# Loading the first two experts' weights straight into their split buffers during the last image, with the SBUF layout, table timing and waits rearranged to suit

A Trainium2 kernel in raw Bass, reviewed for correctness before it was run.

## The reference

~~~python
import numpy as np
import jax
import jax.numpy as jnp
def _softmax(x, axis=-1):
    return jax.nn.softmax(x, axis=axis)
def _gelu(x):
    return jax.nn.gelu(x, approximate=True)
def _silu(x):
    return jax.nn.silu(x)
def _sigmoid(x):
    return jax.nn.sigmoid(x)
def _layernorm(x, axis=-1, eps=1e-05):
    m = jnp.mean(x, axis=axis, keepdims=True)
    v = jnp.var(x, axis=axis, keepdims=True)
    return (x - m) / jnp.sqrt(v + eps)
def _scatter_add(tgt, idx, src, axis=0):
    return tgt.at[idx].add(src)
def _segment_sum(src, seg, n):
    return jax.ops.segment_sum(src, seg, n)
kernel_name = 'mk_conv_attn_hybrid_d2_conv_nchw512_r2_9337fd'
def setup_inputs(seed: int=0):
    np.random.seed(seed)
    _w = jnp.asarray
    def _rec_inputs():
        import jax
        import jax.numpy as jnp
        _gk = jax.random.key(seed)
        x = 7.22e-05 + 1 * jax.random.normal(jax.random.fold_in(_gk, 1), (4, 256, 32, 32), jnp.float32)
        return x
    x = _rec_inputs()
    def _L0_conv_setup():
        import jax, jax.numpy as jnp
        import numpy as np
        NUM_GROUPS = 32
        EPS = 1e-05
        def _group_norm(x, weight, bias):
            b, c, h, w = x.shape
            xg = x.reshape(b, NUM_GROUPS, c // NUM_GROUPS, h, w)
            mean = jnp.mean(xg, axis=(2, 3, 4), keepdims=True)
            var = jnp.var(xg, axis=(2, 3, 4), keepdims=True)
            xg = (xg - mean) * jax.lax.rsqrt(var + EPS)
            xn = xg.reshape(b, c, h, w)
            return xn * weight[None, :, None, None] + bias[None, :, None, None]
        key = jax.random.key(seed)
        ks = jax.random.split(key, 4)
        C = 256
        x = jax.random.normal(ks[0], (4, C, 32, 32), dtype=jnp.float32)
        gn_weight = jnp.ones((C,), jnp.float32)
        gn_bias = jnp.zeros((C,), jnp.float32)
        qkv_w = jax.random.normal(ks[1], (3 * C, C), dtype=jnp.float32) / np.sqrt(C)
        qkv_b = jnp.zeros((3 * C,), jnp.float32)
        out_w = jax.random.normal(ks[2], (C, C), dtype=jnp.float32) / np.sqrt(C)
        out_b = jnp.zeros((C,), jnp.float32)
        return {'x': x, 'gn_weight': gn_weight, 'gn_bias': gn_bias, 'qkv_w': qkv_w, 'qkv_b': qkv_b, 'out_w': out_w, 'out_b': out_b}
    _L0_conv_all = _L0_conv_setup()
    _L0_conv_in = {k: v for k, v in _L0_conv_all.items() if k in ('gn_weight', 'gn_bias', 'qkv_w', 'qkv_b', 'out_w', 'out_b')}
    del _L0_conv_all
    def _L1_attn_setup():
        import jax, jax.numpy as jnp
        import numpy as np
        D = 256
        def _resmlp(x, W1, W2):
            return x + jax.nn.silu(x @ W1) @ W2
        key = jax.random.key(seed)
        ks = jax.random.split(key, 12)
        s = 1.0 / np.sqrt(D)
        mk = lambda k: jax.random.normal(k, (D, D), dtype=jnp.float32) * s
        return {'x': jax.random.normal(ks[0], (4, 2048, D), dtype=jnp.float32), 'qW1': mk(ks[1]), 'qW2': mk(ks[2]), 'kW1': mk(ks[3]), 'kW2': mk(ks[4]), 'vW1': mk(ks[5]), 'vW2': mk(ks[6]), 'aWq': mk(ks[7]), 'aWk': mk(ks[8]), 'aWv': mk(ks[9]), 'Wout': mk(ks[10])}
    _L1_attn_all = _L1_attn_setup()
    _L1_attn_in = {k: v for k, v in _L1_attn_all.items() if k in ('qW1', 'qW2', 'kW1', 'kW2', 'vW1', 'vW2', 'aWq', 'aWk', 'aWv', 'Wout')}
    del _L1_attn_all
    def _L1_ffn_setup():
        import jax, jax.numpy as jnp
        import numpy as np
        NUM_EXPERTS = 8
        TOP_K = 2
        LN_EPS = 1e-05
        def _layernorm(x, g, b):
            mu = jnp.mean(x, axis=-1, keepdims=True)
            var = jnp.mean(jnp.square(x - mu), axis=-1, keepdims=True)
            return (x - mu) * jax.lax.rsqrt(var + LN_EPS) * g + b
        key = jax.random.key(seed)
        ks = jax.random.split(key, 8)
        B, S, D, F, E = (8, 2048, 256, 1024, NUM_EXPERTS)
        return {'x': jax.random.normal(ks[0], (B, S, D), dtype=jnp.float32), 'gate_w': jax.random.normal(ks[1], (D, E), dtype=jnp.float32) * 0.02, 'w1': jax.random.normal(ks[2], (E, D, F), dtype=jnp.float32) * 0.02, 'b1': jnp.zeros((E, F), dtype=jnp.float32), 'w2': jax.random.normal(ks[3], (E, F, D), dtype=jnp.float32) * 0.02, 'b2': jnp.zeros((E, D), dtype=jnp.float32), 'ln_g': jnp.ones((D,), dtype=jnp.float32), 'ln_b': jnp.zeros((D,), dtype=jnp.float32)}
    _L1_ffn_all = _L1_ffn_setup()
    _L1_ffn_in = {k: v for k, v in _L1_ffn_all.items() if k in ('gate_w', 'w1', 'b1', 'w2', 'b2', 'ln_g', 'ln_b')}
    del _L1_ffn_all
    return {'x': x, 'L0_conv_gn_weight': _L0_conv_in['gn_weight'], 'L0_conv_gn_bias': _L0_conv_in['gn_bias'], 'L0_conv_qkv_w': _L0_conv_in['qkv_w'], 'L0_conv_qkv_b': _L0_conv_in['qkv_b'], 'L0_conv_out_w': _L0_conv_in['out_w'], 'L0_conv_out_b': _L0_conv_in['out_b'], 'L1_attn_qW1': _L1_attn_in['qW1'], 'L1_attn_qW2': _L1_attn_in['qW2'], 'L1_attn_kW1': _L1_attn_in['kW1'], 'L1_attn_kW2': _L1_attn_in['kW2'], 'L1_attn_vW1': _L1_attn_in['vW1'], 'L1_attn_vW2': _L1_attn_in['vW2'], 'L1_attn_aWq': _L1_attn_in['aWq'], 'L1_attn_aWk': _L1_attn_in['aWk'], 'L1_attn_aWv': _L1_attn_in['aWv'], 'L1_attn_Wout': _L1_attn_in['Wout'], 'L1_ffn_gate_w': _L1_ffn_in['gate_w'], 'L1_ffn_w1': _L1_ffn_in['w1'], 'L1_ffn_b1': _L1_ffn_in['b1'], 'L1_ffn_w2': _L1_ffn_in['w2'], 'L1_ffn_b2': _L1_ffn_in['b2'], 'L1_ffn_ln_g': _L1_ffn_in['ln_g'], 'L1_ffn_ln_b': _L1_ffn_in['ln_b']}
def reference(x, L0_conv_gn_weight, L0_conv_gn_bias, L0_conv_qkv_w, L0_conv_qkv_b, L0_conv_out_w, L0_conv_out_b, L1_attn_qW1, L1_attn_qW2, L1_attn_kW1, L1_attn_kW2, L1_attn_vW1, L1_attn_vW2, L1_attn_aWq, L1_attn_aWk, L1_attn_aWv, L1_attn_Wout, L1_ffn_gate_w, L1_ffn_w1, L1_ffn_b1, L1_ffn_w2, L1_ffn_b2, L1_ffn_ln_g, L1_ffn_ln_b):
    import jax
    import jax.numpy as jnp
    def _L0_conv_ref(x, gn_weight, gn_bias, qkv_w, qkv_b, out_w, out_b):
        import jax, jax.numpy as jnp
        import numpy as np
        NUM_GROUPS = 32
        EPS = 1e-05
        def _group_norm(x, weight, bias):
            b, c, h, w = x.shape
            xg = x.reshape(b, NUM_GROUPS, c // NUM_GROUPS, h, w)
            mean = jnp.mean(xg, axis=(2, 3, 4), keepdims=True)
            var = jnp.var(xg, axis=(2, 3, 4), keepdims=True)
            xg = (xg - mean) * jax.lax.rsqrt(var + EPS)
            xn = xg.reshape(b, c, h, w)
            return xn * weight[None, :, None, None] + bias[None, :, None, None]
        b, c, h, w = x.shape
        xn = _group_norm(x, gn_weight, gn_bias)
        qkv = jnp.einsum('bchw,oc->bohw', xn, qkv_w) + qkv_b[None, :, None, None]
        q, k, v = jnp.split(qkv, 3, axis=1)
        q = q.transpose(0, 2, 3, 1).reshape(b, h * w, c)
        k = k.reshape(b, c, h * w)
        v = v.transpose(0, 2, 3, 1).reshape(b, h * w, c)
        scores = jnp.einsum('bic,bcj->bij', q, k) * c ** (-0.5)
        attn = jax.nn.softmax(scores, axis=-1)
        out = jnp.einsum('bij,bjc->bic', attn, v)
        out = out.reshape(b, h, w, c).transpose(0, 3, 1, 2)
        out = jnp.einsum('bchw,oc->bohw', out, out_w) + out_b[None, :, None, None]
        return out + xn
    def _L1_attn_ref(x, qW1, qW2, kW1, kW2, vW1, vW2, aWq, aWk, aWv, Wout):
        import jax, jax.numpy as jnp
        import numpy as np
        D = 256
        def _resmlp(x, W1, W2):
            return x + jax.nn.silu(x @ W1) @ W2
        q = _resmlp(x, qW1, qW2) @ aWq
        k = _resmlp(x, kW1, kW2) @ aWk
        v = _resmlp(x, vW1, vW2) @ aWv
        attn = jnp.einsum('bqd,bkd->bqk', q, k)
        attn = jax.nn.softmax(attn, axis=1)
        out = jnp.einsum('bqk,bkd->bqd', attn, v)
        return out @ Wout
    def _L1_ffn_ref(x, gate_w, w1, b1, w2, b2, ln_g, ln_b):
        import jax, jax.numpy as jnp
        import numpy as np
        NUM_EXPERTS = 8
        TOP_K = 2
        LN_EPS = 1e-05
        def _layernorm(x, g, b):
            mu = jnp.mean(x, axis=-1, keepdims=True)
            var = jnp.mean(jnp.square(x - mu), axis=-1, keepdims=True)
            return (x - mu) * jax.lax.rsqrt(var + LN_EPS) * g + b
        B, S, D = x.shape
        E = gate_w.shape[1]
        x_norm = _layernorm(x, ln_g, ln_b)
        xf = x_norm.reshape(B * S, D)
        logits = xf @ gate_w
        probs = jax.nn.softmax(logits, axis=-1)
        dispatch_w, expert_idx = jax.lax.top_k(probs, TOP_K)
        combine = jnp.sum(jax.nn.one_hot(expert_idx, E, dtype=xf.dtype) * dispatch_w[..., None], axis=1)
        out = jnp.zeros_like(xf)
        for e in range(E):
            h = jax.nn.gelu(xf @ w1[e] + b1[e], approximate=False)
            y = h @ w2[e] + b2[e]
            out = out + combine[:, e:e + 1] * y
        return x + out.reshape(B, S, D)
    def _gn(v, G=32, eps=1e-05):
        B_, C_, H_, W_ = v.shape
        g = v.reshape(B_, G, C_ // G, H_, W_)
        m = jnp.mean(g, axis=(2, 3, 4), keepdims=True)
        s = jnp.var(g, axis=(2, 3, 4), keepdims=True)
        return ((g - m) / jnp.sqrt(s + eps)).reshape(v.shape)
    def _ln_c(v, eps=1e-06):
        m = jnp.mean(v, axis=1, keepdims=True)
        s = jnp.var(v, axis=1, keepdims=True)
        return (v - m) / jnp.sqrt(s + eps)
    def _ln_t(v, eps=1e-05):
        m = jnp.mean(v, axis=-1, keepdims=True)
        s = jnp.var(v, axis=-1, keepdims=True)
        return (v - m) / jnp.sqrt(s + eps)
    def _to_tokens(v):
        B_, C_, H_, W_ = v.shape
        return v.reshape(B_, C_, H_ * W_).transpose(0, 2, 1)
    def _from_tokens(t, like):
        B_, C_, H_, W_ = like.shape
        return t.transpose(0, 2, 1).reshape(B_, C_, H_, W_)
    x = _L0_conv_ref(x, L0_conv_gn_weight, L0_conv_gn_bias, L0_conv_qkv_w, L0_conv_qkv_b, L0_conv_out_w, L0_conv_out_b)
    t = _to_tokens(x)
    t = t + _L1_attn_ref(_ln_t(t), L1_attn_qW1, L1_attn_qW2, L1_attn_kW1, L1_attn_kW2, L1_attn_vW1, L1_attn_vW2, L1_attn_aWq, L1_attn_aWk, L1_attn_aWv, L1_attn_Wout)
    t = t + _L1_ffn_ref(_ln_t(t), L1_ffn_gate_w, L1_ffn_w1, L1_ffn_b1, L1_ffn_w2, L1_ffn_b2, L1_ffn_ln_g, L1_ffn_ln_b)
    x = _from_tokens(t, x)
    return x
_drawn_inputs = setup_inputs
def setup_inputs(seed=0):
    import zlib
    import numpy as np
    out = dict(_drawn_inputs(seed))
    spreads = {'L0_conv_gn_weight': (1.0, 0.2),
     'L0_conv_gn_bias': (0.0, 0.1),
     'L0_conv_qkv_b': (0.0, 0.1),
     'L0_conv_out_b': (0.0, 0.1),
     'L1_ffn_b1': (0.0, 0.8),
     'L1_ffn_b2': (0.0, 0.787),
     'L1_ffn_ln_g': (1.0, 0.6),
     'L1_ffn_ln_b': (0.0, 0.8)}
    factors = {'L1_ffn_gate_w': 4.202, 'L1_ffn_w1': 5.065, 'L1_ffn_w2': 4.727}
    for name, (base, spread) in spreads.items():
        noise = np.random.default_rng([zlib.crc32(name.encode()), seed]).standard_normal(out[name].shape)
        drawn = base * np.exp(spread * noise) if base else spread * noise
        out[name] = jnp.asarray(drawn.astype(out[name].dtype))
    for name, factor in factors.items():
        out[name] = (out[name] * factor).astype(out[name].dtype)
    return out
~~~

## The kernel before

This version passed the check below.

Parts that the change does not touch are left out, as marked.

~~~python
from contextlib import ExitStack
import concourse.bass as bass
from concourse import mybir
P = 128
ALU = mybir.AluOpType
ACT = mybir.ActivationFunctionType
AXX = mybir.AxisListType.X
F32 = mybir.dt.float32
F32R = mybir.dt.float32r
I32 = mybir.dt.int32
PASSES = ((0, 0), (0, 1), (1, 0))
Q1, K1, V1, AQ, AK, SQ, VO, VA, QA, KA, VB = range(11)
DIRECT = 5
def at(turn, per_turn, n):
    return turn * per_turn + n
def hybrid_block_kernel(nc, x, q_w, k_w, v_w, oT, q_b, v_b, out_b, gn, W1, W2T, a_qk, a_vT, Wout,
                        gate_w, w1, b1, w2, b2, ln_g, ln_b, out):
    B, C, T = x.shape
    KC = C // P
    NT = T // P
    HALF = 512
    NH = T // HALF
    TOK = B * T
    TILES = TOK // P
    E = gate_w.shape[1]
    FF = w1.shape[2]
    FC = FF // P
    GROUP = C // 32
    STEP = 256
    SUB = STEP // P
    STEPS = TOK * 2 // STEP + E
    PAIRS = STEPS // 2
    GN_EPS = LN_EPS = 1e-5
    SKIP = 2 * TOK
    CAP = TOK + STEP
    ROW = C + 16
    WEIGHT, NUMBER = C, C + E
    PAD = E * CAP
    A_STEPS = 12
    B_STEPS = STEPS - A_STEPS
    LOOP_AT = A_STEPS // 2
# ... lines 42 to 45 left out
    acc_d = nc.dram_tensor("acc_rows", (TOK, C), F32, kind="Internal").ap()
    sorted_d = nc.dram_tensor("sorted_rows", (PAD + STEP, ROW), F32, kind="Internal").ap()
# ... lines 48 to 51 left out
    with ctx:
        def psum(name, cols):
            return ctx.enter_context(nc.psum_tensor(name, [P, cols], F32))
        def sem(name):
            return ctx.enter_context(nc.semaphore(name))
        def sb(name, shape, dt=F32, scope=ctx):
            return scope.enter_context(nc.sbuf_tensor(name, shape, dt))
# ... lines 59 to 178 left out
        tl_mv = bs("tl_mv", [P, NT, 2])
        tl_nm = bs("tl_nm", [P, NT])
        tl_eps = bs("tl_eps", [P, 2, NT])
        tl_r = bs("tl_r", [P, 2, NT])
        tl_nb = bs("tl_nb", [P, 2, NT])
        tl_s = bs("tl_s", [P, NT])
        old_b = bs("old_b", [P, E])
        old_steps = bs("old_steps", [P, 1], I32)
        batch_scope.close()
        ex_scope = ExitStack()
        def es(name, shape, dt=F32):
            return sb(name, shape, dt, ex_scope)
        es("to_64", [P, 16])
        def halves(name, shape):
            return [es(f"{name}{i}", shape, F32R) for i in range(2)]
        w1s, w2s = [halves("w1s0", [P, KC, FF])], [halves("w2s0", [P, FC, C])]
        w1r = es("w1r", [P, 2, KC * FF])
        w2r = es("w2r", [P, 2, FC * C])
        w1s.append(halves("w1s1", [P, KC, FF]))
        w2s.append(halves("w2s1", [P, FC, C]))
        y_w = es("y_w", [P, 2, SUB, C])
        es("past_tok", [P, 2048 - 16])
        h32 = es("h32", [P, 4, STEP])
        y_b = es("y_b", [P, SUB, C])
        es("past_y", [P, 16])
        es("past_prob", [P, 512 - 16 + 64])
        hs = [es(f"hs{i}", [P, FC, STEP], F32R) for i in range(2)]
        G, G_OLD = TILES // 4, (TILES - NT) // 4
        rows = es("rows", [P, G, 4, C])
        es("past_tail", [P, NT * ROW + NT * C + 4096 - G * 4 * C])
        xt = [[es(f"xt{n}{i}", [P, KC, STEP], F32R) for i in range(2)] for n in range(2)]
        xg = es("xg", [P, 2, SUB, ROW])
        b1t = es("b1t", [P, 2, FC])
        b2t = es("b2t", [P, 2, C])
        es("past_us", [P, 4096 - 2048 - 2 * SUB * ROW - 2 * FC - 2 * C])
        pad_row = es("pad_row", [P, ROW])
        ex_scope.close()
        cols_out = sb("cols_out", [P, G, KC, HALF], F32, ex_scope)
        ex_scope.close()
        S = {}
        def signal(name):
# ... lines 220 to 320 left out
        R = (parts("u", 0, 0) + parts("u", 1, 0) + parts("p", 0, 0) + parts("p", 1, 0)
# ... lines 322 to 324 left out
        RG = len(R)
        R_DVE = [sum(k != "v" for k, *_ in R[:g + 1]) for g in range(RG)]
        RD = R_DVE[-1]
        R_BANKS = (4, 5, 6, 7)
        TN_AT = 5
        H1_AT = 8
        GATE_AT = 10
        GATE_MM = {13 + n: range(2 * n, 2 * n + 2) for n in range(NT // 2)}
        GATE_READ = 17
        PE_GN = {14: 0, 18: 1}
        DVE_GN = {10: 0, 15: 1, 18: 2, 19: 3}
        GN_BANK = 1
        RANK_AT = 21
        RANK_BANK = 3
        CNT = NT * E
        EARLY = {4: (0, 1), 5: (2, 3), 6: (4, 5), 7: (6, 7)}
        W_AT = {0: (0,), 1: (1,), 3: (2,), 4: (3,), 5: (4,), 6: (5,), 7: (6, 7)}
        STATS_AT = {(0, 1): 0, (0, 3): 1}
        NORMAL_AT = {(0, 6): 0, (1, 1): 1}
        AFFINE_AT = {(1, 1): (0, 0), (1, 2): (0, 1), (1, 5): (1, 0), (1, 6): (1, 1)}
        TURN_AT = {(1, 5): 0, (2, 0): 1, (2, 3): 2, (2, 6): 3}
        COLUMNS_AT = {(2, 0): 0, (2, 3): 1, (2, 6): 2, (3, 1): 3}
        GATE_TILES_AT = {(3, 2): (0, 1), (3, 3): (2, 3), (3, 4): (4, 5), (3, 5): (6, 7)}
        READ_AT = (3, 7)
        TOPS_AT = {(4, 0): (0, 1, 2), (4, 1): (3, 4, 5), (4, 2): (6, 7)}
        CHOOSE_AT = (4, 3)
        RANKS_AT = (4, 5)
        EXP_AT = (4, 7)
        SLOTS_AT = (5, 0)
        WEIGH_AT = (5, 1)
        TABLE_AT = {(5, 2): 0, (5, 4): 1, (5, 6): 2, (9, 2): 3}
        ROWS_AT = {5: (0,), 6: (1, 2, 3), 7: (4, 5), 8: (6, 7)}
        STREAM_AT = {(4, 0): 0, (4, 2): 1, (5, 1): 2, (5, 5): 3, (6, 1): 4, (6, 5): 5, (7, 1): 6, (7, 5): 7}
        PADS_AT = {6: (0, 1), 7: (2, 3, 4), 9: (5, 6, 7, 8)}
        ROWS_OUT_AT = 8
        OUT_FIRST = 3
        FOLDS = (SQ, VO, VA, QA, KA, VB)
        FOLD_BANK = (4, 5, 4, 5, 6, 7)
        FOLD_AT = (1, 2, 5, 6, 7, 8)
        HI_AT = (3, 4, 6, 7, 8, 9)
        block = ctx.enter_context(nc.Block())
        PJ = 8
# ... lines 367 to 372 left out
        A_IN = 8 * 16
        B_IN = 14 * 16
        @block.sync
        def _(sp):
# ... lines 377 to 395 left out
            for k in range(KC):
                sp.dma_start(gate_sb[:, k, :], gate_w[k * P:(k + 1) * P, :]).then_inc(wb_in, 16)
            def image(b, first, last):
                if not last:
                    sp.wait_ge(av_mm, at(b, NT, NT))
                    sp.sem_inc(sp_held, 1)
                    sp.dma_start(xn[:, :, :], x_d[b + 1] if isinstance(b, int) else
                                 x_d[bass.ds(b + 1, 1)].rearrange("b p k t -> (b p) k t")
                                 ).then_inc(x_in, 16)
            def rows_of(b):
                sp.wait_ge(r_ready, at(b, NT, NT))
                sp.sem_inc(sp_held, 1)
                sp.dma_start(acc_t[:, bass.ds(b * NT, NT), :], r_out[:, :, :]).then_inc(tok_out, 16)
            image(0, True, False)
            with sp.Fori(1, B - 1) as b:
                rows_of(b - 1)
                image(b, False, False)
            rows_of(B - 2)
            sp.wait_ge(r_mm, B * RG)
            sp.wait_ge(tab_a, 1)
            def weights(n, e):
                sp.dma_start(w1r[:, n, :].rearrange("p (k f) -> p k f", k=KC),
                             w1_d[bass.ds(e, 1)].rearrange("e p k f -> (e p) k f")).then_inc(w1_in[n], 16)
                sp.dma_start(w2r[:, n, :].rearrange("p (f c) -> p f c", f=FC),
                             w2_d[bass.ds(e, 1)].rearrange("e p f c -> (e p) f c")).then_inc(w2_in[n], 16)
            def no_weights(n, u):
                sp.wait_ge(w1_in[n], at(u, 16, 0))
                sp.sem_inc(w1_in[n], 16)
                sp.wait_ge(w2_in[n], at(u, 16, 0))
                sp.sem_inc(w2_in[n], 16)
            def biases(n, e):
                sp.dma_start(b1t[:, n, :], b1[bass.ds(e, 1)].rearrange("e p f -> (e p) f")
                             ).then_inc(b_in[n], 16)
                sp.dma_start(b2t[:, n, :], b2[bass.ds(e, 1), :].to_broadcast((P, C))).then_inc(b_in[n], 16)
            def gather(s, n, first):
                if not first:
                    sp.wait_ge(xt_mm, at(s, 1, -1))
                    sp.sem_inc(sp_held, 1)
                    sp.wait_ge(noted, at(s, 2, -2))
                    sp.sem_inc(sp_held, 1)
                row = sp.value_load(row_of[0:1, bass.ds(s, 1)], min_val=0, max_val=PAD)
                sp.dma_start(xg[:, n, :, :], sorted_d[bass.ds(row, STEP), :].rearrange("(h p) c -> p h c", p=P)
                             ).then_inc(g_in[n], 16)
            def expert(s):
                return sp.value_load(expert_of[0:1, bass.ds(s, 1)], min_val=0, max_val=E - 1)
            def load_weights(s, n, u):
                sp.wait_ge(ws_act, at(s, 8, -8))
                sp.sem_inc(sp_held, 1)
                sp.wait_ge(ws_dve, at(s, 8, -8))
                sp.sem_inc(sp_held, 1)
                with sp.If(sp.value_load(fresh[0:1, bass.ds(s, 1)], min_val=0, max_val=1) == 1):
                    weights(n, expert(s))
                with sp.Else():
                    no_weights(n, u)
            def load_biases(s, n):
                sp.wait_ge(h_act, at(s, FC, -FC))
                sp.sem_inc(sp_held, 1)
                sp.wait_ge(y_dve, at(s, 1, -1))
                sp.sem_inc(sp_held, 1)
                biases(n, expert(s))
            weights(0, expert(0))
            biases(0, expert(0))
            sp.wait_ge(rows_free, B)
            gather(0, 0, True)
            gather(1, 1, True)
            weights(1, expert(1))
            biases(1, expert(1))
            def steps(i):
                for n in range(2):
                    s = i * 2 + n
                    unrolled = isinstance(i, int)
                    if unrolled and s == A_STEPS - 2:
                        sp.wait_ge(tab_b, 1)
                    load_weights(s + 2, n, i + 1)
                    if unrolled and s == A_STEPS - 2:
                        sp.wait_ge(pad_in, (E + 1) * 16)
                        sp.wait_ge(rows_in, B * NT * 2 * 16)
                    gather(s + 2, n, False)
                    if not (unrolled and s == 0):
                        load_biases(s + 1, 1 - n)
                    if unrolled:
                        if s in PADS_AT:
# ... lines 478 to 521 left out
        def _(pool):
# ... lines 523 to 558 left out
            def send_rows(b, tiles):
# ... lines 560 to 562 left out
                for t in tiles:
                    for k in range(2):
                        g.indirect_dma_start(out=sorted_d, out_offset=bass.IndirectOffsetOnAxis(
                            ap=slot_i[:, k, t:t + 1], axis=0), in_=xf[:, t, :], in_offset=None,
                            bounds_check=PAD - 1, oob_is_err=True).then_inc(rows_in, 16)
            def image(b, first, last):
                if not first:
                    tail_scales(b - 1, 0)
# ... lines 571 to 617 left out
            def note_step(s, n, u):
# ... lines 619 to 624 left out
                g.tensor_copy(now_w[:, n, :].unsqueeze(2),
                              xg[:, n, :, bass.ds(e + WEIGHT, 1)]).then_inc(noted, 1)
            def scatter(s, n):
                pool.wait_ge(noted, at(s, 2, 2))
                pool.wait_ge(y_act, at(s, 1, 1))
                pool.sem_inc(y_free, 1)
                for h in range(SUB):
                    g.indirect_dma_start(out=acc_d, out_offset=bass.IndirectOffsetOnAxis(
                        ap=now_s[:, n, h:h + 1], axis=0), in_=y_w[:, n, h, :], in_offset=None,
                        bounds_check=TOK - 1, oob_is_err=False, compute_op=ALU.add).then_inc(added, 16)
            def steps(i):
                for n in range(2):
# ... lines 637 to 660 left out
        def _(act):
# ... lines 662 to 666 left out
            def folded_hi(n):
                act.wait_ge(w_fold, FOLD_AT[n])
                if FOLDS[n] == VA:
                    a.copy(raw_vo[:, :], bank(FOLD_BANK[n])).then_inc(vo_ready, 1)
                a.copy(flat_h[:, FOLDS[n], :], bank(FOLD_BANK[n])).then_inc(w_hi, 1)
            def norm_hi(b, k):
                act.wait_ge(xn_done, at(b, KC, k + 1))
                a.copy(xs[0][:, k, :], xn[:, k, :]).then_inc(xn_hi, 1)
            def stream(b, j):
                if j % 4 == 0:
# ... lines 677 to 696 left out
            def image(b, first, last):
# ... lines 698 to 715 left out
                def hi1(i):
                    w(pt_mm, NT, i + 1)
                    if i >= 2:
                        w(av_mm, NT, i - 1)
                    a.copy(pr[0][:, i % 2, :], bank(4, count=2)).then_inc(pt_hi, 1)
                def hi_tn(h):
                    w(tn_mm, 2, h + 1)
# ... lines 723 to 731 left out
                if first:
                    act.wait_ge(wb_in, B_IN)
                    a.copy(flat_h[:, 0:DIRECT, :], raw[:, 4:4 + DIRECT, :]).then_inc(w_hi, 1)
                else:
                    for j in range(4):
# ... lines 737 to 760 left out
                def hi2(i):
                    w(p2_exp, NT, i + 1)
                    if i >= 2:
                        w(av2_mm, NT, i - 1)
                    a.copy(pr[0][:, i % 2, :], prob[:, i % 2, :]).then_inc(p2_hi, 1)
                n_u = 0
                for gi, (kind, o, n, m) in enumerate(R):
# ... lines 768 to 775 left out
                    elif kind == "p":
                        a.copy((qs, ks)[o][0][:, m, n * HALF:(n + 1) * HALF], src).then_inc(r_act, 1)
                    else:
                        a.copy(v32[:, 2 * n:2 * n + 2, :].rearrange("p j c -> p (j c)"), src).then_inc(r_act, 1)
                    if gi == RG - 3:
                        exp2(0)
                        hi2(0)
                    if not first and gi == RG - 4:
                        route_exp(b - 1)
                    if gi == TN_AT - 1:
                        hi_tn(1)
                    if not first and gi in (GATE_AT, GATE_AT + 1):
                        gate_columns(b - 1, gi - GATE_AT)
                for i in range(NT):
                    if i > 0:
                        exp2(i)
                        hi2(i)
                    if not last and i in (2, 3):
                        norm_hi(b + 1, i - 2)
                    if last:
                        for piece in EARLY.get(i, ()):
                            w_piece(0, 0, 0, piece)
            def w_piece(s, n, u, f):
                first = isinstance(s, int) and s < 2
                if f % 4 == 0:
                    act.wait_ge((w1_in, w2_in)[f // 4][n], at(u, 16, 16))
                    if not first:
                        act.wait_ge((h_mm, y_mm)[f // 4], at(s, FC, -FC))
                c = slice(f % 4 * 512, (f % 4 + 1) * 512)
                hi = (w1s, w2s)[f // 4][n][0][:, :, :].rearrange("p a b -> p (a b)")
                a.copy(hi[:, c], (w1r, w2r)[f // 4][:, n, c]).then_inc(ws_act, 1)
            for k in range(KC):
                norm_hi(0, k)
            folded_hi(0)
            folded_hi(1)
            image(0, True, False)
            with act.Fori(1, B - 1) as b:
                image(b, False, False)
            image(B - 1, False, True)
            def x_hi(s, n):
                act.wait_ge(xt_mm, at(s, 1, 1))
                at_bank = 0 if isinstance(s, int) and s == 0 else 6
                a.copy(xt[n][0][:, :, :].rearrange("p k t -> p (k t)"), bank(at_bank)).then_inc(xt_hi, 1)
            def columns(q):
                h, k = divmod(q, KC)
                act.wait_ge(xf_mm, 2 * (B - 1) + q + 1)
                a.copy(xfT[:, k, h * HALF:(h + 1) * HALF], bank(7)).then_inc(xf_col, 1)
            x_hi(0, 0)
            def on(s, f):
                if (s, f) in NORMAL_AT:
                    normal(B - 1, NORMAL_AT[s, f])
                if (s, f) in STREAM_AT:
                    stream(B - 1, STREAM_AT[s, f])
                if (s, f) in COLUMNS_AT:
                    columns(COLUMNS_AT[s, f])
                if (s, f) == EXP_AT:
                    route_exp(B - 1)
            def fresh_at(s):
                return act.value_load(fresh[0:1, bass.ds(s, 1)], min_val=0, max_val=1) == 1
            def steps(i):
                for n in range(2):
                    s = i * 2 + n
                    act.wait_ge(b_in[n], at(i, 32, 32))
                    if isinstance(i, int):
                        chunks(i, n, True)
                    else:
                        with act.If(fresh_at(s + 1)):
                            chunks(i, n, True)
                        with act.Else():
                            act.wait_ge(ws_act, at(s, 8, 8))
                            act.sem_inc(ws_act, 8)
                            chunks(i, n, False)
            def chunks(i, n, split):
                s = i * 2 + n
                new = isinstance(i, int) and i == 0
                for f in range(FC):
                    gi = n * FC + f
                    act.wait_ge(h_mm, at(i, 2 * FC, gi + 1))
                    if not (new and gi < 4):
                        act.wait_ge(h_lo, at(i, 2 * FC, gi - 3))
                    a.activation(h32[:, gi % 4, :], bank(gi % 4, STEP), ACT.Gelu,
                                 bias=b1t[:, n, f:f + 1]).then_inc(h_act, 1)
                    if split:
                        w_piece(s + 1, 1 - n, (i if n == 0 else i + 1), f)
                    if f == 2:
                        x_hi(s + 1, 1 - n)
# ... lines 862 to 882 left out
            for gi in range(G):
                act.wait_ge(o_mm, gi + 1)
                a.copy(cols_out[:, gi, 0, :], bank(2 * (gi % 2))).then_inc(o_act, 1)
        @block.vector
        def _(dve):
# ... lines 888 to 905 left out
            def folded_lo(n):
                dve.wait_ge(w_hi, HI_AT[n])
                v.tensor_tensor(flat_l[:, FOLDS[n], :], bank(FOLD_BANK[n]), flat_h[:, FOLDS[n], :].bitcast(F32),
                                ALU.subtract).then_inc(w_lo, 1)
            def group_stats(b, at_bank, part):
                def w(s, per, n):
# ... lines 912 to 944 left out
            def group_lo(b, k):
                dve.wait_ge(xn_hi, at(b, KC, k + 1))
                v.tensor_tensor(xs[1][:, k, :], xn[:, k, :], xs[0][:, k, :].bitcast(F32),
                                ALU.subtract).then_inc(xn_lo, 1)
            def tail_add(b, h):
                dve.wait_ge(av2_mm, at(b, NT, NT))
# ... lines 951 to 994 left out
            def choose(b):
                settle()
                step(v.tensor_copy(top_f[:, :, :], top_i[:, :, 0:2].rearrange("p t k -> p k t")))
                v.tensor_tensor(shifted[:, :, :], logits[:, :, :], wide(top8[:, :, 0]),
                                ALU.subtract).then_inc(shift_done, 1)
                settle()
                step(v.tensor_tensor(is_top[:, :, :, :].rearrange("p k t e -> p (k t) e"),
# ... lines 1002 to 1055 left out
            SHIFT = STEP.bit_length() - 1
            def table_a1():
                step(v.tensor_single_scalar(blocks_i[:, :], cnt_i[:, :], SHIFT, ALU.logical_shift_right))
                step(v.tensor_scalar(pad_at[:, :], cnt_i[:, :], STEP - 1, None, ALU.add))
# ... lines 1060 to 1070 left out
                step_experts(step_a, ends_a, 0, A_STEPS)
            def table_a2():
                n = slice(0, A_STEPS)
                step(v.scalar_tensor_tensor(coef[:, :], starts[:, :], -float(STEP), expert_row[:, :],
# ... lines 1075 to 1160 left out
            def image(b, first, last):
                def w(s, per, n):
                    dve.wait_ge(s, at(b, per, n))
                def project_lo(gi):
                    w(pj_hi, PJ, gi + 1)
                    if gi < 4:
                        n, m = gi // 2, gi % 2
                        c = slice(n * HALF, (n + 1) * HALF)
                        v.scalar_tensor_tensor(qs[1][:, m, c], bank(gi), s_bias[:, m:m + 1],
                                               qs[0][:, m, c].bitcast(F32),
                                               ALU.add, ALU.subtract).then_inc(pj_lo, 1)
                    else:
                        j = gi - 4
                        v.tensor_tensor(vs[1][:, 2 * j:2 * j + 2, :].rearrange("p j c -> p (j c)"),
                                        bank(gi),
                                        vs[0][:, 2 * j:2 * j + 2, :].rearrange("p j c -> p (j c)").bitcast(F32),
                                        ALU.subtract).then_inc(pj_lo, 1)
                def max1(i):
                    w(s_mm, NT, i + 1)
                    v.tensor_reduce(neg_max[:, i:i + 1], bank(2 * (i % 2), count=2), AXX, ALU.max,
                                    negate=True).then_inc(s_max, 1)
                def lo1(i):
                    w(pt_hi, NT, i + 1)
                    v.tensor_tensor(pr[1][:, i % 2, :], bank(4, count=2), pr[0][:, i % 2, :].bitcast(F32),
                                    ALU.subtract).then_inc(pt_lo, 1)
                    step(v.reciprocal(row_inv[:, i:i + 1], row_sum[:, i:i + 1]))
                def out1(i):
# ... lines 1188 to 1199 left out
                def norm1(i):
                    w(ln_out, NT, i + 1)
                    v.tensor_scalar(tn[:, i, :], tok[:, i, :], ln_mv[:, i, 0:1], ln_r[:, i:i + 1],
                                    ALU.subtract, ALU.mult).then_inc(tn_tok, 1)
                def lo_tn(h):
                    w(tn_hi, 2, h + 1)
                    c = slice(h * HALF, (h + 1) * HALF)
                    v.tensor_tensor(xs[1][:, :, c], bank(2 * h, count=2).rearrange("p (k t) -> p k t", k=KC),
                                    xs[0][:, :, c].bitcast(F32), ALU.subtract).then_inc(tn_lo, 1)
                project_lo(0)
                project_lo(1)
# ... lines 1211 to 1225 left out
                if first:
                    dve.wait_ge(w_hi, 5)
                    v.tensor_tensor(flat_l[:, 0:DIRECT, :], raw[:, 4:4 + DIRECT, :],
                                    flat_h[:, 0:DIRECT, :].bitcast(F32), ALU.subtract).then_inc(w_lo, 1)
                    for n in range(2, len(FOLDS)):
                        folded_lo(n)
# ... lines 1232 to 1253 left out
                for gi, (kind, o, n, m) in enumerate(R):
# ... lines 1255 to 1257 left out
                    if kind == "u":
# ... lines 1259 to 1261 left out
                        v.tensor_tensor(dst[1][:, m, c], prob[:, n_u % 2, 0:HALF], dst[0][:, m, c].bitcast(F32),
                                        ALU.subtract).then_inc(r_dve, 1)
                        n_u += 1
                    elif kind == "p":
                        v.tensor_tensor((qs, ks)[o][1][:, m, c], bank(R_BANKS[gi % 4]),
                                        (qs, ks)[o][0][:, m, c].bitcast(F32), ALU.subtract).then_inc(r_dve, 1)
                    if not first and gi == 2:
                        affine(b - 1, 1, 1)
                    if gi == TN_AT - 1:
                        lo_tn(1)
                    if not last and gi in DVE_GN:
                        group_stats(b + 1, GN_BANK, DVE_GN[gi])
                    if not first:
                        if gi == GATE_READ:
                            gate_read(b - 1)
                            tops(range(0, 4))
                        if gi == GATE_READ + 1:
                            tops(range(4, NT))
                        if gi == GATE_READ + 2:
                            choose(b - 1)
                        if gi == RANK_AT + 1:
                            slots(b - 1, RANK_BANK, 0)
                        if gi == RANK_AT + 2:
                            weigh(b - 1)
                settle()
                v.memset(spare[:, :], 0.0).then_inc(u_read, 1)
                def max2(i):
                    w(s2_mm, NT, i + 1)
                    v.tensor_reduce(neg_max[:, i:i + 1], bank(2 * (i % 2), count=2), AXX, ALU.max,
                                    negate=True).then_inc(s2_max, 1)
                def lo2(i):
                    w(p2_hi, NT, i + 1)
                    v.tensor_tensor(pr[1][:, i % 2, :], prob[:, i % 2, :], pr[0][:, i % 2, :].bitcast(F32),
                                    ALU.subtract).then_inc(p2_lo, 1)
                def values2(i):
                    w(p2_exp, NT, i + 1)
                    if i >= 2:
                        w(av2_mm, NT, i - 1)
                    step(v.reciprocal(row_inv[:, i:i + 1], row_sum[:, i:i + 1]))
                    settle()
                    step(v.tensor_scalar(vk[0][:, i % 2, :], v32[:, i, :], row_inv[:, i:i + 1], None, ALU.mult))
                    settle()
                    v.scalar_tensor_tensor(vk[1][:, i % 2, :], v32[:, i, :], row_inv[:, i:i + 1],
                                           vk[0][:, i % 2, :].bitcast(F32), ALU.mult,
                                           ALU.subtract).then_inc(v2_done, 1)
                max2(0)
                w(r_act, RG, RG - 3)
                values2(0)
                lo2(0)
                max2(1)
                for i in range(NT):
                    if i > 0:
                        w(r_act, RG, RG - 3 + i // 2)
                        values2(i)
                        lo2(i)
                    if i + 2 < NT:
                        max2(i + 2)
                    if last:
                        if i == 0:
                            table_a1()
                        if i == 1:
                            table_a2()
                        for piece in EARLY.get(i, ()):
                            w_piece(0, 0, 0, piece)
                    if not last:
                        if i in (1, 2):
                            group_apply(b + 1, i - 1)
                        if i in (3, 4):
                            group_lo(b + 1, i - 3)
            def w_piece(s, n, u, f):
                dve.wait_ge(ws_act, at(s, 8, f + 1))
                c = slice(f % 4 * 512, (f % 4 + 1) * 512)
                hi, lo = [a[:, :, :].rearrange("p a b -> p (a b)") for a in (w1s, w2s)[f // 4][n]]
                v.tensor_tensor(lo[:, c], (w1r, w2r)[f // 4][:, n, c], hi[:, c].bitcast(F32),
                                ALU.subtract).then_inc(ws_dve, 1)
            for part in range(3):
                group_stats(0, 3, part)
            dve.wait_ge(wa_in, A_IN)
            group_stats(0, 3, 3)
            for k in range(KC):
                group_apply(0, k)
            bias_columns()
            for k in range(KC):
                group_lo(0, k)
            folded_lo(0)
# ... lines 1347 to 1362 left out
            def x_lo(s, n):
                dve.wait_ge(xt_hi, at(s, 1, 1))
                at_bank = 0 if isinstance(s, int) and s == 0 else 6
                v.tensor_tensor(xt[n][1][:, :, :].rearrange("p k t -> p (k t)"), bank(at_bank),
                                xt[n][0][:, :, :].rearrange("p k t -> p (k t)").bitcast(F32),
                                ALU.subtract).then_inc(xt_lo, 1)
            def y_bias(s, n, first):
                dve.wait_ge(y_mm, at(s, FC, FC))
                if not first:
                    dve.wait_ge(y_act, at(s, 1, 0))
# ... lines 1373 to 1388 left out
                if (s, f) == CHOOSE_AT:
                    choose(B - 1)
                if (s, f) == SLOTS_AT:
                    slots(B - 1, 7, 0)
                if (s, f) == WEIGH_AT:
                    weigh(B - 1)
                if (s, f) in TABLE_AT:
                    (table_b1, table_b2, table_b3, table_old)[TABLE_AT[s, f]]()
            def fresh_at(s):
                return dve.value_load(fresh[0:1, bass.ds(s, 1)], min_val=0, max_val=1) == 1
            def steps(i):
                for n in range(2):
                    s = i * 2 + n
                    dve.wait_ge(b_in[n], at(i, 32, 32))
                    if isinstance(i, int) and s == 0:
                        chunks(i, n, True)
                    else:
                        saved = count[0]
                        with dve.If(fresh_at(s + 1)):
                            chunks(i, n, True)
                        count[0] = saved
                        with dve.Else():
                            dve.wait_ge(ws_dve, at(s, 8, 8))
                            dve.sem_inc(ws_dve, 8)
                            chunks(i, n, False)
            def chunks(i, n, split):
                s = i * 2 + n
                new = isinstance(i, int) and i == 0
                for f in range(FC):
                    gi = n * FC + f
                    dve.wait_ge(h_act, at(i, 2 * FC, gi + 1))
                    if not (new and n == 0):
                        dve.wait_ge(y_mm, at(i, 2 * FC, gi + 1 - FC))
                    v.tensor_copy(hs[0][:, f, :], h32[:, gi % 4, :]).then_inc(h_hi, 1)
                    dve.wait_ge(h_hi, at(i, 2 * FC, gi + 1))
                    v.tensor_tensor(hs[1][:, f, :], h32[:, gi % 4, :], hs[0][:, f, :].bitcast(F32),
                                    ALU.subtract).then_inc(h_lo, 1)
                    if f == 1 and not (new and n == 0):
                        y_bias(s - 1, 1 - n, new)
# ... lines 1428 to 1447 left out
        def _(pe):
            t = nc.tensor
            def three(out, left, right, first=True, last=True, **more):
                for n, (l, r) in enumerate(PASSES):
                    ins = t.matmul(out, left[l], right[r], start=first and n == 0, stop=last and n == 2, **more)
# ... lines 1453 to 1463 left out
            def group_average(b, at_bank, part):
                pe.wait_ge(gn_stat, at(b, 2, part + 1))
                if part == 0:
                    t.matmul(bank(at_bank)[:, 0:2 * KC], same_group[:, :],
                             gn_mv[:, :, :].rearrange("p k s -> p (k s)"),
                             start=True, stop=True).then_inc(gn_mm, 1)
                else:
                    t.matmul(bank(at_bank)[:, 8:8 + KC], same_group[:, :], gn_d2[:, :],
                             start=True, stop=True).then_inc(gn_mm, 1)
            def gate_turn(b):
                for h in range(2):
# ... lines 1475 to 1489 left out
            def ranks(b, at_bank, c):
# ... lines 1491 to 1499 left out
                t.matmul(out[:, c + CNT:c + CNT + E], ones[:, :], enew[:, :],
                         start=True, stop=True).then_inc(rank_mm, 1)
            def project(b, gi):
                out = bank(gi)
# ... lines 1504 to 1514 left out
                ins.then_inc(pj_mm, 1)
            def image(b, first, last):
                def w(s, per, n):
                    pe.wait_ge(s, at(b, per, n))
# ... lines 1519 to 1704 left out
            def first_product(i, s, n, f, new):
# ... lines 1706 to 1708 left out
                if f == 0:
                    pe.wait_ge(ws_dve, at(s, 8, 4))
                if not (new and gi < 4):
                    pe.wait_ge(h_act, at(i, 2 * FC, gi - 3))
                for k in range(KC):
                    ins = three(bank(gi % 4, STEP), [a[:, k, f * P:(f + 1) * P] for a in w1s[n % 2]],
                                [a[:, k, :] for a in xt[n % 2]], k == 0, k == KC - 1)
                ins.then_inc(h_mm, 1)
            def second_product(i, s, n, f, new):
                gi = n * FC + f
                pe.wait_ge(h_lo, at(i, 2 * FC, gi + 1))
                if f % 2 == 0:
                    pe.wait_ge(ws_dve, at(s, 8, 5 + f // 2))
                if f == 0:
                    if new:
# ... lines 1724 to 1726 left out
                for h in range(SUB):
                    ins = three(bank(4 + n)[:, h * C:(h + 1) * C], [a[:, f, h * P:(h + 1) * P] for a in hs],
                                [a[:, f, :] for a in w2s[n]], f == 0 and h == 0, f == FC - 1,
                                skip_group_check=True)
                ins.then_inc(y_mm, 1)
            def turn_q(q):
                h, k = divmod(q, KC)
# ... lines 1734 to 1754 left out
            AHEAD = 3
# ... lines 1756 to 1773 left out
            with pe.Fori(LOOP_AT, PAIRS) as i:
                with is_live(pe, i):
                    steps(i)
            pe.wait_ge(h_act, at(final_step(pe), FC, FC))
            for gi in range(G):
                pe.wait_ge(r_in[gi], 16)
# ... lines 1780 to 1787 left out
CONSTANTS = 7
R_CONSTANTS = 19
OWN_IMAGE = 117
def kernel(**inputs):
# ... lines 1792 to 1796 left out
    B, C, H, W = x.shape
    def chunks(v):
        return v.reshape(-1, P).T
    qkv_w, qkv_b = a["L0_conv_qkv_w"], a["L0_conv_qkv_b"]
    E, F = a["L1_ffn_b1"].shape
# ... lines 1802 to 1818 left out
    for name, v in args.items():
        v = np.ascontiguousarray(v)
        arrays[f"in_{name}"] = v
        aps[name] = nc.dram_tensor(f"in_{name}", v.shape, mybir.dt.from_np(v.dtype), kind="ExternalInput").ap()
    aps["out"] = nc.dram_tensor("out_tokens", (B, C, H * W), F32, kind="ExternalOutput").ap()
# ... lines 1824 to 1827 left out
~~~

## The change

The weights of expert steps 0 and 1 are loaded by DMA directly into the memory of their low halves. ScalarE then copies out the high half and VectorE subtracts in place, so both steps are split while the last image's second attention still runs. Step 0 therefore no longer has to split step 1's weights. The raw staging buffers `w1r` and `w2r` move behind the four split buffers and are first filled for step 2, after the last score matmul. The first routing table is computed earlier so that the loads can start sooner.

~~~diff
--- before.py
+++ after.py
@@ -190,13 +190,20 @@
             return sb(name, shape, dt, ex_scope)
         es("to_64", [P, 16])
         def halves(name, shape):
             return [es(f"{name}{i}", shape, F32R) for i in range(2)]
-        w1s, w2s = [halves("w1s0", [P, KC, FF])], [halves("w2s0", [P, FC, C])]
+        here = ExitStack()
+        in_lo = []
+        for n in range(4):
+            sb(f"past_hi{n}", [P, KC * FF], F32, here)
+            in_lo.append(sb(f"in_lo{n}", [P, KC * FF], F32, here))
+        here.close()
+        w1s, w2s = [], []
+        for n in range(2):
+            w1s.append(halves(f"w1s{n}", [P, KC, FF]))
+            w2s.append(halves(f"w2s{n}", [P, FC, C]))
         w1r = es("w1r", [P, 2, KC * FF])
         w2r = es("w2r", [P, 2, FC * C])
-        w1s.append(halves("w1s1", [P, KC, FF]))
-        w2s.append(halves("w2s1", [P, FC, C]))
         y_w = es("y_w", [P, 2, SUB, C])
         es("past_tok", [P, 2048 - 16])
         h32 = es("h32", [P, 4, STEP])
         y_b = es("y_b", [P, SUB, C])
@@ -336,9 +343,9 @@
         GN_BANK = 1
         RANK_AT = 21
         RANK_BANK = 3
         CNT = NT * E
-        EARLY = {4: (0, 1), 5: (2, 3), 6: (4, 5), 7: (6, 7)}
+        EARLY = {1: (0, 1), 2: (2, 3), 3: (4, 5, 6), 4: (7, 8), 5: (9, 10), 6: (11, 12, 13), 7: (14, 15)}
         W_AT = {0: (0,), 1: (1,), 3: (2,), 4: (3,), 5: (4,), 6: (5,), 7: (6, 7)}
         STATS_AT = {(0, 1): 0, (0, 3): 1}
         NORMAL_AT = {(0, 6): 0, (1, 1): 1}
         AFFINE_AT = {(1, 1): (0, 0), (1, 2): (0, 1), (1, 5): (1, 0), (1, 6): (1, 1)}
@@ -417,8 +424,13 @@
                 sp.dma_start(w1r[:, n, :].rearrange("p (k f) -> p k f", k=KC),
                              w1_d[bass.ds(e, 1)].rearrange("e p k f -> (e p) k f")).then_inc(w1_in[n], 16)
                 sp.dma_start(w2r[:, n, :].rearrange("p (f c) -> p f c", f=FC),
                              w2_d[bass.ds(e, 1)].rearrange("e p f c -> (e p) f c")).then_inc(w2_in[n], 16)
+            def whole_weights(n, e):
+                sp.dma_start(in_lo[2 * n][:, :].rearrange("p (k f) -> p k f", k=KC),
+                             w1_d[bass.ds(e, 1)].rearrange("e p k f -> (e p) k f")).then_inc(w1_in[n], 16)
+                sp.dma_start(in_lo[2 * n + 1][:, :].rearrange("p (f c) -> p f c", f=FC),
+                             w2_d[bass.ds(e, 1)].rearrange("e p f c -> (e p) f c")).then_inc(w2_in[n], 16)
             def no_weights(n, u):
                 sp.wait_ge(w1_in[n], at(u, 16, 0))
                 sp.sem_inc(w1_in[n], 16)
                 sp.wait_ge(w2_in[n], at(u, 16, 0))
@@ -452,15 +464,16 @@
                 sp.sem_inc(sp_held, 1)
                 sp.wait_ge(y_dve, at(s, 1, -1))
                 sp.sem_inc(sp_held, 1)
                 biases(n, expert(s))
-            weights(0, expert(0))
-            biases(0, expert(0))
+            for n in range(2):
+                whole_weights(n, expert(n))
+            for n in range(2):
+                biases(n, expert(n))
             sp.wait_ge(rows_free, B)
             gather(0, 0, True)
             gather(1, 1, True)
-            weights(1, expert(1))
-            biases(1, expert(1))
+            sp.wait_ge(s2_mm, B * NT)
             def steps(i):
                 for n in range(2):
                     s = i * 2 + n
                     unrolled = isinstance(i, int)
@@ -793,15 +806,19 @@
                     if not last and i in (2, 3):
                         norm_hi(b + 1, i - 2)
                     if last:
                         for piece in EARLY.get(i, ()):
-                            w_piece(0, 0, 0, piece)
+                            in_place(piece // 8, piece % 8)
+            def in_place(n, f):
+                if f % 4 == 0:
+                    act.wait_ge((w1_in, w2_in)[f // 4][n], 16)
+                c = slice(f % 4 * 512, (f % 4 + 1) * 512)
+                hi = (w1s, w2s)[f // 4][n][0][:, :, :].rearrange("p a b -> p (a b)")
+                a.copy(hi[:, c], in_lo[2 * n + f // 4][:, c]).then_inc(ws_act, 1)
             def w_piece(s, n, u, f):
-                first = isinstance(s, int) and s < 2
                 if f % 4 == 0:
                     act.wait_ge((w1_in, w2_in)[f // 4][n], at(u, 16, 16))
-                    if not first:
-                        act.wait_ge((h_mm, y_mm)[f // 4], at(s, FC, -FC))
+                    act.wait_ge((h_mm, y_mm)[f // 4], at(s, FC, -FC))
                 c = slice(f % 4 * 512, (f % 4 + 1) * 512)
                 hi = (w1s, w2s)[f // 4][n][0][:, :, :].rearrange("p a b -> p (a b)")
                 a.copy(hi[:, c], (w1r, w2r)[f // 4][:, n, c]).then_inc(ws_act, 1)
             for k in range(KC):
@@ -836,9 +853,9 @@
                 for n in range(2):
                     s = i * 2 + n
                     act.wait_ge(b_in[n], at(i, 32, 32))
                     if isinstance(i, int):
-                        chunks(i, n, True)
+                        chunks(i, n, s > 0)
                     else:
                         with act.If(fresh_at(s + 1)):
                             chunks(i, n, True)
                         with act.Else():
@@ -1280,8 +1297,11 @@
                         if gi == GATE_READ + 2:
                             choose(b - 1)
                         if gi == RANK_AT + 1:
                             slots(b - 1, RANK_BANK, 0)
+                            if last:
+                                table_a1()
+                                table_a2()
                         if gi == RANK_AT + 2:
                             weigh(b - 1)
                 settle()
                 v.memset(spare[:, :], 0.0).then_inc(u_read, 1)
@@ -1313,22 +1333,24 @@
                     if i > 0:
                         w(r_act, RG, RG - 3 + i // 2)
                         values2(i)
                         lo2(i)
+                    if last:
+                        for piece in EARLY.get(i, ()):
+                            in_place(piece // 8, piece % 8)
                     if i + 2 < NT:
                         max2(i + 2)
-                    if last:
-                        if i == 0:
-                            table_a1()
-                        if i == 1:
-                            table_a2()
-                        for piece in EARLY.get(i, ()):
-                            w_piece(0, 0, 0, piece)
                     if not last:
                         if i in (1, 2):
                             group_apply(b + 1, i - 1)
                         if i in (3, 4):
                             group_lo(b + 1, i - 3)
+            def in_place(n, f):
+                dve.wait_ge(ws_act, 8 * n + f + 1)
+                c = slice(f % 4 * 512, (f % 4 + 1) * 512)
+                hi, lo = [a[:, :, :].rearrange("p a b -> p (a b)") for a in (w1s, w2s)[f // 4][n]]
+                v.tensor_tensor(lo[:, c], in_lo[2 * n + f // 4][:, c], hi[:, c].bitcast(F32),
+                                ALU.subtract).then_inc(ws_dve, 1)
             def w_piece(s, n, u, f):
                 dve.wait_ge(ws_act, at(s, 8, f + 1))
                 c = slice(f % 4 * 512, (f % 4 + 1) * 512)
                 hi, lo = [a[:, :, :].rearrange("p a b -> p (a b)") for a in (w1s, w2s)[f // 4][n]]
@@ -1400,9 +1422,9 @@
                 for n in range(2):
                     s = i * 2 + n
                     dve.wait_ge(b_in[n], at(i, 32, 32))
                     if isinstance(i, int) and s == 0:
-                        chunks(i, n, True)
+                        chunks(i, n, False)
                     else:
                         saved = count[0]
                         with dve.If(fresh_at(s + 1)):
                             chunks(i, n, True)
~~~

## The check

The check is the build for the chip, then a run in the instruction-level simulator with its race detector on. The run must end, and the outputs must be finite and agree with the reference within bounds. The ways it can end:

A. it passes
B. a data race: two accesses to the same memory (SBUF, PSUM or DRAM) that nothing orders, a PSUM bank conflict among them
C. a semaphore race: a wait that different increments can meet, or an increment or clear that is not ordered with a wait and can change what the wait sees
D. deadlock or hang: instructions wait on each other for ever, whether the build finds the cycle, the simulator stops, or the run times out
E. NaN or inf turns up in an output or on the way
F. wrong values: finite, but they differ from the reference by more than the check allows
G. a read of memory that was never written or still holds another tile's data, or an access out of bounds
H. the build refuses the kernel: no space, an operand or instruction that the hardware rules do not allow, or a check of the builder such as low-precision accumulation
I. the chip stops the program with an error

## The review, before the run

**Layout.** The `here` scope allocates `past_hi`/`in_lo` pairs of 2048 floats. After `here.close()` the halves are allocated in the order w1s0 hi, lo, w2s0 hi, lo, w1s1, w2s1. So `in_lo[2n]` is the low half of `w1s[n]` and `in_lo[2n+1]` that of `w2s[n]`. The total size is unchanged and the later buffers keep their addresses.

**In-place split.** The order is DMA, `w1_in`/`w2_in` at 16, ACT copy, `ws_act` at `8 * n + f + 1`, DVE subtract, `ws_dve`. The DMA page says only the full 16 shows that all data has landed, and ACT waits for 16. The DVE output and first input are the same addresses, element by element. Safe.

**Counts.** `EARLY` names pieces 0 to 15 once each, so `ws_act` and `ws_dve` reach 16 before step 1. Step 0 adds none, and step 1 begins at `at(2, 8, f + 1)` = 17. The DVE else-branch in step 1 waits for 16 and adds 8. PE wants 4 and 12 for steps 0 and 1. All consistent. Dropping `first` from ACT's `w_piece` is right, because it is now called only for steps 2 and up.

**Deadlock.** ACT's first `in_place` is at i = 1, after its whole R loop, so `r_mm` is already full. `tab_a` should come from the table calls at `RANK_AT + 1`. DVE's `max2(i + 2)` now follows the pieces, but ACT's pieces at trip i need only `exp2(i)`, `hi2(i)` and a DMA. No cycle.

**Aliasing with the image phase.** The DMAs into the first 16384 floats follow `r_mm >= B * RG`. The second expert's load no longer waits for `rows_free`. That is safe if this span held the projection weights, whose allocation is not shown. `sp.wait_ge(s2_mm, B * NT)` guards the new place of `w1r`/`w2r`, which suggests that `qs`/`ks` lay there. Some race risk remains. Both bias loads moved earlier and go to the old `us` region, free after R.

**Least trusted place: the contents of `w1r`/`w2r` at steps 2 and 3.** SP's `load_weights(s + 2, n, i + 1)` loads only if `fresh[s + 2]` is 1. Otherwise `no_weights` merely raises the semaphores. DVE branches on `fresh` too. ACT in the unrolled pairs does not: `chunks(i, n, s > 0)` always runs `w_piece(s + 1, ...)`, which copies `w1r[:, n, c]` and `w2r[:, n, c]` over the high halves.

Before the change this was harmless. `weights(0, ...)` and `weights(1, ...)` had filled the staging buffers, so a step that was not fresh copied the same numbers again. Now `whole_weights` fills only `in_lo`.

If step 2 has step 0's expert, `w1r[:, 0]` and `w2r[:, 0]` have never received weights. During step 1, ACT passes `w1_in[0] >= 32`, satisfied by `no_weights`, and overwrites the good high half with leftovers of the image phase. DVE leaves the low half alone. Step 2 multiplies with garbage. Step 3 can fail likewise against step 1.

Is that case reached? The steps appear to take one full 256-row block of the first three images each. Those images give 6144 assignments, 768 per expert on average, or three blocks. If steps 0 and 2 share an expert, `fresh[2]` should be 0. Steps 1 and 3 sharing an expert breaks step 3. With uneven routing, one of these is more likely than not. The definition of `fresh` is not shown, but staging by parity implies a comparison with step s − 2.

The leftovers are probably finite attention operands, ordered by semaphores. The symptom would be 256 badly wrong expert rows, with no race and no NaN.

Chances: A 0.27, B 0.10, C 0.02, D 0.03, E 0.02, F 0.51, G 0.03, H 0.02, I 0.00.

Forecast: F

## The result

The version read memory that it had not written, or went out of bounds.

~~~text
RuntimeError: Attempt to read data for sbuf tensor w1r (id: 142) accessed memory that's potentially conflicting with
  - qs0 (line 58, 
~~~

## The repair

A later version passed the same check. Against the failing version:

~~~diff
--- before.py
+++ after.py
@@ -847,20 +847,20 @@
                     columns(COLUMNS_AT[s, f])
                 if (s, f) == EXP_AT:
                     route_exp(B - 1)
             def fresh_at(s):
                 return act.value_load(fresh[0:1, bass.ds(s, 1)], min_val=0, max_val=1) == 1
             def steps(i):
                 for n in range(2):
                     s = i * 2 + n
                     act.wait_ge(b_in[n], at(i, 32, 32))
-                    if isinstance(i, int):
-                        chunks(i, n, s > 0)
+                    if isinstance(i, int) and s == 0:
+                        chunks(i, n, False)
                     else:
                         with act.If(fresh_at(s + 1)):
                             chunks(i, n, True)
                         with act.Else():
                             act.wait_ge(ws_act, at(s, 8, 8))
                             act.sem_inc(ws_act, 8)
                             chunks(i, n, False)
             def chunks(i, n, split):
                 s = i * 2 + n
@@ -883,21 +883,23 @@
             def y_scale(s, n, first):
                 act.wait_ge(y_dve, at(s, 1, 1))
                 act.wait_ge(noted, at(s, 2, 2))
                 if not first:
                     act.wait_ge(y_free, at(s, 1, 0))
                 for h in range(SUB):
                     ins = a.activation(y_w[:, n, h, :], y_b[:, h, :], ACT.Copy,
                                        scale=now_w[:, n, h:h + 1])
                 ins.then_inc(y_act, 1)
+            act.wait_ge(tab_a, 1)
             for i in range(LOOP_AT):
+                if i == LOOP_AT - 1:
+                    act.wait_ge(tab_b, 1)
                 steps(i)
-            act.wait_ge(tab_b, 1)
             with act.Fori(LOOP_AT, PAIRS) as i:
                 with is_live(act, i):
                     steps(i)
             s_end = final_step(act)
             y_scale(s_end, 1, False)
             for gi in range(G):
                 act.wait_ge(o_mm, gi + 1)
                 a.copy(cols_out[:, gi, 0, :], bank(2 * (gi % 2))).then_inc(o_act, 1)
         @block.vector
~~~

## Which parts matter

Each of these was run through the same check:

- only the part of the repair at lines 856 to 857 (from `if isinstance(i, int):`) of the failing version: passed the check
- only the part of the repair at lines 892 to 894 (from `for i in range(LOOP_AT):`) of the failing version: read memory that it had not written, or went out of bounds, as before

## Why

**The fault.** In the unrolled steps ScalarE splits the next step's weights whether or not they were loaded:

`if isinstance(i, int):`
`chunks(i, n, s > 0)`

For every unrolled step after step 0 this runs `w_piece(s + 1, ...)`, which copies `(w1r, w2r)[f // 4][:, n, c]` into the high half. SP fills that staging area only under a condition. `load_weights` calls `weights(n, expert(s))` when `fresh[s]` is 1. Otherwise it calls `no_weights(n, u)`, which moves no data: after a wait on each, it adds 16 to `w1_in[n]` and `w2_in[n]`.

**Why it used to be harmless.** Before the change, `weights(0, expert(0))` and `weights(1, expert(1))` filled both halves of `w1r` and `w2r` at the start. An unconditional copy for a step that was not fresh re-copied the numbers last loaded into that slot. The change sends those first loads to `in_lo` through `whole_weights`. The first write to a half of `w1r` is now the first fresh load for that slot, made for step 2 or 3 or a later one.

**The order of events, counted for step 1.** Here i = 0 and n = 1, so ScalarE calls `w_piece(2, 0, 1, f)`.
- At f = 0 it waits for `w1_in[0]` to reach `at(1, 16, 16)` = 32.
- `whole_weights` gave the first 16. If step 2 is not fresh, `no_weights` gives the other 16 with no DMA.
- The wait passes, and ScalarE reads `w1r[:, 0, 0:512]`, which nothing has written under that name.

Step 2 does the same for slot 1 through `w_piece(3, 1, 1, f)`. The message names `qs0` as a tensor in conflict with these bytes, and is cut off there. The simulator refuses a read like this copy's of bytes that still belong to an earlier tensor. `w1r` is named rather than `w2r`, which fits: pieces 0 to 3 read `w1r` first. VectorE is not the reader, as far as the printed lines show, since from step 1 on its splitting already stood under `dve.If(fresh_at(s + 1))`; and the part of the repair that passed alone changes ScalarE's code and no other engine's.

**The repair.** The lines at 856 to 857 remove the fault; alone, they passed the check. Only step 0 is now exempt, and every other step takes `act.If(fresh_at(s + 1))`. When the next step is not fresh, ScalarE adds 8 to `ws_act` and copies no weights.

This is a cure, not a silencing, because the good high half made by `in_place` is no longer overwritten. The counts hold. At step 1 the else-branch waits for `at(1, 8, 8)` = 16, which the sixteen `EARLY` pieces supply, and raises it to 24, where step 2 begins.

The lines at 892 to 894, the waits on `tab_a` and `tab_b`, do not remove this fault: alone, they failed as before. They belong to the new reads of `fresh` by ScalarE, yet the other part passed without them. An order already exists through `b_in`:
- SP waits for `tab_a` before any bias load, and ScalarE waits for `b_in` at every step.
- SP waits for `tab_b` at s = 10, before `load_biases(11, 1)`. ScalarE's step 11, which reads `fresh[12]`, waits for that load.

The added waits state the order directly.

**Not settled.** The message as printed gives no step and no slot, and the definition of `fresh` is left out. It is therefore not shown whether step 2 or step 3 tripped. How far the outputs would have been off is not run.

## On a chip

Very likely harm: by the code, ScalarE would copy what earlier tensors left there, `qs0` being the one that the message names, over a correct high half, VectorE would leave the low half alone, and the expert products would use the mixture until that slot was next loaded. This would give wrong rows, and nothing in the code shown would report it. It rests on the code alone; nothing was run on a chip.

## The review in hindsight

The review found the cause and named it as the place to trust least: "ACT in the unrolled pairs does not", set against SP's `no_weights` and the loss of the first fill of `w1r`/`w2r`. It then chose F and gave G only 0.03.

The step that went wrong is "The symptom would be 256 badly wrong expert rows", drawn from leftovers that the review took to be finite and ordered. It assumed that the read would go through and be judged by its values. The review had itself written that `w1r[:, 0]` had "never received weights", and had inferred from `sp.wait_ge(s2_mm, B * NT)` that `qs`/`ks` lay at those addresses. A read of a tensor that was allocated over closed scopes and never written is a read of memory that was never written or still holds another tensor's data. In the simulator that fault comes at the read itself, before any output is compared.

## What to carry to other kernels

When a change moves the first fill of a buffer elsewhere, list every remaining reader of the old buffer and check that each runs only when a write has happened. Compare the conditions on every engine: here, for the unrolled steps after step 0, SP and VectorE branched on `fresh` and ScalarE did not. A semaphore raised by a skip path proves that the step was reached, not that data arrived. If an unwritten buffer lies over an older tensor, expect the simulator to stop at the read rather than at the comparison of outputs.
